# A change to a kernel

A Trainium2 kernel in raw Bass. Each change is traced through the code before it is run; then its result is given, and at the end why.

## The inputs

The reference program's inputs, by name, type and shape:

~~~text
x: float32 [32, 32, 128]
itok_B_0_8: int32 [32]
itok_B_0_2: int32 [32]
condB_tauraws: float32 [32]
cond_256: float32 [32, 32]
condB_bn2: float32 [32]
cond_1024: float32 [32, 128]
itok_B_0_7: int32 [32]
L0_cond_W1: float32 [10, 128, 32]
L0_cond_b1: float32 [10, 32]
L0_cond_W2: float32 [10, 32, 128]
L0_cond_b2: float32 [10, 128]
L0_cond_gamma: float32 [10, 128]
L0_cond_beta: float32 [10, 128]
L0_ffn_w_router: float32 [128, 16]
L0_ffn_w_fc: float32 [16, 128, 64]
L0_ffn_w_gate: float32 [16, 128, 64]
L0_ffn_w_proj: float32 [16, 64, 128]
L1_cond_W1: float32 [128, 32]
L1_cond_b1: float32 [32]
L1_cond_v: float32 [32]
L1_ffn_Wg: float32 [128, 8]
L1_ffn_W1: float32 [8, 128, 512]
L1_ffn_b1: float32 [8, 512]
L1_ffn_W2: float32 [8, 512, 128]
L1_ffn_b2: float32 [8, 128]
L2_cond_tau_ctx: float32 []
L2_cond_Wg: float32 [128, 256]
L2_cond_bg: float32 [128]
L2_cond_Wn1: float32 [32, 128]
L2_cond_bn1: float32 [32]
L2_cond_Wsoma: float32 [128, 128]
L2_cond_bsoma: float32 [128]
L2_cond_Wtemp: float32 [128, 128]
L2_cond_btemp: float32 [128]
L2_cond_Wout: float32 [128, 128]
L2_cond_gamma: float32 [128]
L2_cond_beta: float32 [128]
L2_ffn_U1: float32 [128, 32]
L2_ffn_V1: float32 [32, 512]
L2_ffn_b1: float32 [512]
L2_ffn_U2: float32 [512, 32]
L2_ffn_V2: float32 [32, 128]
L2_ffn_b2: float32 [128]
L3_cond_weight: float32 [8, 128, 128]
L3_cond_bias: float32 [8, 128]
L3_ffn_router_w: float32 [8, 128]
L3_ffn_gate_w: float32 [8, 128, 256]
L3_ffn_gate_b: float32 [8, 256]
L3_ffn_up_w: float32 [8, 128, 256]
L3_ffn_up_b: float32 [8, 256]
L3_ffn_down_w: float32 [8, 256, 128]
L3_ffn_down_b: float32 [8, 128]
~~~

## The kernel

This version passes the check below. Parts that the changes do not touch are left out, as marked.

~~~python
from contextlib import ExitStack
import concourse.bass as bass
from concourse import mybir
F32 = mybir.dt.float32
F32R = mybir.dt.float32r
BF16 = mybir.dt.bfloat16
I32 = mybir.dt.int32
U32 = mybir.dt.uint32
ALU = mybir.AluOpType
ACT = mybir.ActivationFunctionType
X_AXIS = mybir.AxisListType.X
P = 128
B, S, C = 32, 32, 128
N = B * S
TILES = N // P
BPT = P // S
HALF = 512
HALVES = N // HALF
LANGS, ADIM = 10, 32
LCH = (P, P, 64)
E0, H0, CAP = 16, 64, 4
SLOTS = E0 * CAP
E1, FF1 = 8, 512
FCH1 = FF1 // P
TOP1 = N * 2 // E1
RANK_PARTS = P // E1
DENSE1 = 1
SLOT_TILES = TOP1 // P
SPARSE1 = E1 - DENSE1
# ... lines 30 to 37 left out
E3, FF3 = 8, 256
# ... lines 39 to 43 left out
TENSOR_STEPS = [i for i, lag in enumerate(LAG_ORDER) if lag in TENSOR_LAGS]
# ... lines 45 to 50 left out
def lag_bank(i):
    return 2 * (i % 2) if i < 8 else i % 4
def lag_after(i):
# ... lines 54 to 60 stand in the diff
LANG_STEP = P // ADIM
EPS = 1e-5
PACKS = {
    "early": [("pidx", 1), ("eps", 1)],
    "l0_w1": [("w1", LANGS * ADIM), ("b1", 3)],
    "consts": [("ident", P), ("eye32", 32), ("tri_batch", P), ("ones_batch", P), ("tri_all", P),
               ("same_expert", P), ("mask_pre", 32), ("mask_post", 32),
               ("mask_cloze", 32), ("counts", 3), ("iota16", E0), ("iota8", E3),
               ("steps", ROUNDS), ("eye8", 8), ("batch_in_tile", BPT), ("parity", 2), ("lo_w", 1), ("lo_x", 1),
               ("slot_row", 2)],
    "l0_small": [("table", 3 * C), ("w2", 3 * C), ("router", E0)],
# ... lines 72 to 86 left out
WIDTH = {pack: sum(w for _, w in fields) for pack, fields in PACKS.items()}
# ... lines 88 to 91 left out
def program(nc, dram, out):
    ctx = ExitStack()
    with ctx:
        def sb(name, shape, dt=F32):
            return ctx.enter_context(nc.sbuf_tensor(name, shape, dt))
        def sem(name):
            return ctx.enter_context(nc.semaphore(name))
        psum = ctx.enter_context(nc.psum_tensor("psum", [P, 8, HALF], F32))
# ... lines 100 to 103 left out
        pos_dram = nc.dram_tensor("slot_of_token", [E1, N], BF16).ap()
        def field(pack, name):
            at = 0
            for f, w in PACKS[pack]:
                if f == name:
                    return packs[pack][:, at:at + w]
                at += w
            raise KeyError(name)
        ident, eye32, pidx = field("consts", "ident"), field("consts", "eye32"), field("early", "pidx")
        x_tok = sb("x_tok", [P, TILES, C])
        x_ch = sb("x_ch", [P, N])
# ... lines 115 to 117 left out
        loaded = {name: sem("loaded_" + name) for name in list(WIDTH) + ["slot_no", "ids", "types", "x_ch", "x_ch2", "x_tok"]}
# ... lines 119 to 126 left out
        ones_f = sb("ones_f", [P, P])
        ids_f = sb("ids_f", [P, 3 * B])
        types_f = sb("types_f", [P, TILES])
        lang_h = sb("lang_h", [LANGS, N], BF16)
        with nc.sbuf_tensor("xt_lo", [P, TILES, C], F32R) as xt_lo:
            pass
        with nc.sbuf_tensor("pos_rows_c", [P, N], BF16) as pos_rows_c:
# ... lines 134 to 144 left out
        consts_ready = sem("consts_ready")
        with nc.sbuf_tensor("big", [P, 8 * N], F32) as big:
            pass
        with nc.sbuf_tensor("put_0", [P, SLOT_TILES, N], F32R) as put_0, \
                nc.sbuf_tensor("put_1", [P, SLOT_TILES, N], F32R) as put_1, \
                nc.sbuf_tensor("hid_s", [P, FCH1, TOP1], F32) as hid_s, \
                nc.sbuf_tensor("x_s", [P, 2, 2, TOP1], F32R) as x_s, \
                nc.sbuf_tensor("y_s", [P, 2, 2, SLOT_TILES, C], F32R) as y_s:
# ... lines 153 to 165 left out
        with nc.sbuf_tensor("three", [P, 3 * N], F32) as three:
# ... lines 167 to 171 left out
        with nc.sbuf_tensor("res0", [P, TILES, C], F32) as res0:
# ... lines 173 to 178 left out
        with nc.sbuf_tensor("c0", [P, TILES, C], F32) as c0, \
                nc.sbuf_tensor("c0_ch", [P, N], F32) as c0_ch, \
                nc.sbuf_tensor("lg", [P, TILES, E0], F32) as lg:
# ... lines 182 to 200 left out
        with nc.sbuf_tensor("comb", [P, TILES, 2, E0, CAP], F32) as comb, \
                nc.sbuf_tensor("comb_t", [P, TILES, P], F32) as comb_t:
            pass
        x_rows = sb("x_rows", [P, SPARSE1 * SLOT_TILES, ROW1])
        under_comb = sb("under_comb", [P, 2 * N - SPARSE1 * SLOT_TILES * ROW1])
        slot_in = quarter[0].rearrange("p (e t i c) -> p e t i c", e=E0, t=TILES, i=BPT)
# ... lines 207 to 209 left out
        slot_ch = quarter[3].rearrange("p (t i e c) -> p t i e c", t=TILES, i=BPT, e=E0)
        with nc.sbuf_tensor("slot_out", [P, B // 2, C], F32) as slot_out:
            pass
        with nc.sbuf_tensor("first_hot", [P, TILES, TOP1], F32R) as first_hot:
# ... lines 214 to 220 stand in the diff
        lang_all = big[:, 0:TILES * half_row].rearrange("p (t c) -> p t c", t=TILES)
        lang_rows = lang_all[:, :, 0:3 * C].rearrange("p t (a c) -> p t a c", a=3)
# ... lines 223 to 236 left out
        choice_ready = sem("choice_ready")
        rank_ready = sem("rank_ready")
# ... lines 239 to 257 left out
        soft = mask_tmp
        with nc.sbuf_tensor("soft_e", [P, TILES, S], F32) as soft_e:
# ... lines 260 to 268 stand in the diff
        xtok_pre = sem("xtok_pre")
        xtok_ready = sem("xtok_ready")
# ... lines 271 to 279 left out
        slot_no = sb("slot_no", [P, TOP1])
        slot_no_h = sb("slot_no_h", [P, TOP1], BF16)
        xt_hi = x_hi[:, :].rearrange("p (t c) -> p t c", c=C)
        first_sig = sb("first_sig", [P, TILES, 2], F32R)
        first_gate = sb("first_gate", [P, SLOT_TILES])
# ... lines 285 to 292 left out
        sure = sb("sure", [P, TILES, E1])
        flags_h = sb("flags_h", [P, TILES, 2, E1], BF16)
# ... lines 295 to 301 stand in the diff
        enough_ready = sem("enough_ready")
        count_ready = sem("count_ready")
# ... lines 304 to 308 left out
        pos_stored = sem("pos_stored")
        posrow_loaded = [sem("posrow_loaded_%d" % n) for n in range(3)]
# ... lines 311 to 316 left out
        experts_t = sem("experts_t")
        experts_done = sem("experts_done")
# ... lines 319 to 331 left out
        y1_used = sem("y1_used")
# ... lines 333 to 384 left out
        x2ch_ready = sem("x2ch_ready")
# ... lines 386 to 408 left out
        low2_ready = sem("low2_ready")
        y2_ready = sem("y2_ready")
        x3_ready = sem("x3_ready")
        subj_bias = sb("subj_bias", [P, B])
# ... lines 413 to 419 stand in the diff
        zch_ready = sem("zch_ready")
        lg3_used = sem("lg3_used")
# ... lines 422 to 432 left out
        def _(sp):
            sp.dma_start(ids_i[:, :], dram["ids"]).then_inc(loaded["ids"], 16)
            sp.dma_start(x_ch[:, 0:HALF], dram["x_ch"][:, 0:HALF]).then_inc(loaded["x_ch"], 16)
            for name in ("l0_w1", "early"):
                sp.dma_start(packs[name][:, :], dram[name]).then_inc(loaded[name], 16)
            sp.dma_start(x_ch[:, HALF:N], dram["x_ch"][:, HALF:N]).then_inc(loaded["x_ch2"], 16)
            for name in ("l0_small", "l2_decay"):
                sp.dma_start(packs[name][:, :], dram[name]).then_inc(loaded[name], 16)
            sp.dma_start(x_tok[:, :, :], dram["x"].rearrange("(t p) c -> p t c", p=P)).then_inc(loaded["x_tok"], 16)
            sp.dma_start(packs["consts"][:, :], dram["consts"]).then_inc(loaded["consts"], 16)
            sp.dma_start(types_i[:, :], dram["types"]).then_inc(loaded["types"], 16)
            for h in range(HALVES):
                sp.wait_ge(rows_loaded[h], 64)
# ... lines 446 to 451 stand in the diff
            for name in ("l3_gate", "l3_up"):
                sp.dma_start(packs[name][:, :], dram[name]).then_inc(loaded[name], 16)
# ... lines 454 to 467 stand in the diff
                subject = sp.value_load(ids_i[0:1, 2 * B + b:2 * B + b + 1], min_val=0, max_val=SUBJ - 1)
                sp.dma_start(subj_w[:, b, :], dram["subj_w"][bass.ds(subject, 1), :, :].rearrange("a h o -> (a h) o")
                             ).then_inc(subj_loaded, 16)
            out_v = out.rearrange("b s c -> (b s) c").rearrange("(t p) c -> p t c", p=P)
            for h in range(HALVES):
                sp.wait_ge(y3_used, 2 * E3 + h + 1)
                sp.dma_start(out_v[:, 4 * h:4 * h + 4, :], x_tok[:, 4 * h:4 * h + 4, :]).then_inc(stored, 16)
            sp.wait_ge(stored, 32)
        @block.gpsimd
        def _(pool):
# ... lines 478 to 482 left out
            pool.wait_ge(langtok_ready, BPT)
# ... lines 484 to 487 left out
            pool.wait_ge(loaded["early"], 16)
            nc.gpsimd.memset(ones_f[:, :], 1.0)
            pool.wait_ge(loaded["consts"], 16)
# ... lines 491 to 493 left out
            nc.gpsimd.tensor_scalar(subj_b[:, :], ids_f[0:SUBJ, 2 * B:3 * B], pidx[0:SUBJ, :], None, ALU.is_equal).then_inc(consts_ready, 1)
# ... lines 495 to 499 left out
            def split1(e):
                if e == 0:
                    pool.wait_ge(loaded["l1_w1"], 16)
# ... lines 503 to 505 left out
                elif e >= 2:
                    pool.wait_ge(ups_ready, 2 * (e - 1 - DENSE1))
# ... lines 508 to 526 left out
            pool.wait_ge(loaded["types"], 16)
# ... lines 528 to 532 left out
            for k, name in enumerate(("mask_pre", "mask_post", "mask_cloze")):
# ... lines 534 to 538 left out
                    chain(nc.gpsimd.tensor_scalar(seen[:, :], type_sel[:, k, :], count, None, ALU.mult))
                    continue
                nc.gpsimd.tensor_tensor(mask_tmp[:, :, :], mask, sel, ALU.mult)
# ... lines 542 to 549 stand in the diff
            pool.wait_ge(alpha_ready, 1)
            lags(0)
            pool.wait_ge(xlo_ready, 2)
# ... lines 553 to 555 left out
            def gather_rows(n):
# ... lines 557 to 559 left out
                for s in range(SLOT_TILES):
# ... lines 561 to 572 left out
            pool.wait_ge(loaded["l2_all"], 16)
            pool.wait_ge(ysplit_ready, SPARSE1)
# ... lines 575 to 591 left out
            pool.wait_ge(loaded["l3_gate"], 16)
            pool.wait_ge(loaded["l3_up"], 16)
# ... lines 594 to 599 left out
        def _(pe):
            mm, tr = nc.tensor.matmul, nc.tensor.transpose
# ... lines 602 to 611 left out
            pe.wait_ge(loaded["l0_w1"], 16)
            w1, w2 = field("l0_w1", "w1"), field("l0_small", "w2")
            for h in range(HALVES):
                cols = slice(h * HALF, (h + 1) * HALF)
                pe.wait_ge(loaded[("x_ch", "x_ch2")[h]], 16)
                for k, rows in enumerate(LCH):
                    dst = psum[0:rows, 3 * h + k, :]
                    mm(dst, w1[:, k * P:k * P + rows], x_ch[:, cols], start=True, stop=True).then_inc(ad_ready, 1)
            pe.wait_ge(loaded["l0_small"], 16)
# ... lines 621 to 629 left out
            pe.wait_ge(loaded["consts"], 16)
# ... lines 631 to 655 left out
            for t in range(TILES):
                for i in range(BPT):
                    rows = slice(i * S, (i + 1) * S)
                    last = mm(psum[:, i, t * SLOTS:(t + 1) * SLOTS], c0[rows, t, :],
                              disp[rows, t, :, :].rearrange("p e c -> p (e c)"), start=True, stop=True,
                              tile_position=(i * S, 0))
            last.then_inc(gather_ready, 1)
            def comb_turns(h):
                pe.wait_ge(comb_ready, 1)
                for t in range(4 * h, 4 * h + 4):
                    for a in range(2):
                        last = mm(psum[a * SLOTS:(a + 1) * SLOTS, 5 + h, (t % 4) * P:(t % 4 + 1) * P],
                                  comb[:, t, 0, :, :].rearrange("p e c -> p (e c)"), ident, start=True, stop=True,
                                  tile_position=(0, a * SLOTS))
# ... lines 670 to 726 left out
            pe.wait_ge(loaded["l1_small"], 16)
# ... lines 728 to 750 left out
            def up1(u):
# ... lines 752 to 756 left out
                mm_split(psum[:, u % 3, :], e % 2, k * P, slice(h * HALF, (h + 1) * HALF)).then_inc(up1_ready, 1)
            def downs0(first, last):
                for i in range(first, last):
                    t, k = i // FCH1, i % FCH1
                    if i == 0:
                        pe.wait_ge(loaded["l1_w2"], 16)
                        pe.wait_ge(hid1_ready, 5)
                    if i == 3:
                        pe.wait_ge(hid1_ready, UNITS)
                    if i == 16:
                        pe.wait_ge(ptok_ready, 4)
                    ins = mm(psum[:, DOWN_BANKS[t // 4], (t % 4) * C:(t % 4 + 1) * C], hid[:, 1, k, t * P:(t + 1) * P],
                             field("l1_w2", "w2")[:, k * C:(k + 1) * C], start=(k == 0), stop=(k == FCH1 - 1))
                    if i % 16 == 15:
                        ins.then_inc(y1_ready, 1)
# ... lines 772 to 775 left out
            for r in range(ROUNDS):
# ... lines 777 to 787 left out
                elif r == 4:
                    downs0(0, 3)
                    pe.wait_ge(hid1_ready, 7)
                    for t in range(TILES):
                        last = tr(psum[:, (2, 0)[t // 4], (t % 4) * P:(t % 4 + 1) * P],
                                  pool_ch[:, t * P:(t + 1) * P], ident)
                        if t % 4 == 3:
                            last.then_inc(ptokt_ready, 1)
                elif r == 5:
                    pe.wait_ge(hid1_ready, UNITS)
                    for t in range(TILES):
                        if t == 4:
                            pe.wait_ge(lrow_done, 3)
                        last = tr(psum[:, (1, 7)[t // 4], (t % 4) * P:(t % 4 + 1) * P],
                                  x_lo[:, t * P:(t + 1) * P].bitcast(F32), ident)
# ... lines 803 to 815 stand in the diff
            wide = 2 * E1
            for t in range(TILES):
# ... lines 818 to 821 left out
                    mm(psum[:, 7, 0:wide], tri_all_h[:, :], flags[:, 0:wide], start=False, stop=False)
                    mm(psum[:, 7, wide:TILES * wide], tri_all_h[:, :], flags[:, wide:TILES * wide], start=False, stop=False)
# ... lines 824 to 833 stand in the diff
                for part, src in enumerate((xt_hi, xt_lo)):
                    for t in range(TILES):
                        if part == 0:
                            pe.wait_ge(pos_ready, t + 2)
                        last = mm(psum[:, (TURN_BANKS[0], 1)[part], 0:TOP1], src[:, t, :], first_hot[:, t, :],
                                  start=(t == 0), stop=(t == TILES - 1))
# ... lines 840 to 861 stand in the diff
                    last = tr(psum[:, TURN_BANKS[n % 2], s * P:(s + 1) * P], x_rows[:, n * SLOT_TILES + s, 0:C], ident)
                last.then_inc(xst_ready, 1)
            def ups1(n):
                e = DENSE1 + n
                pe.wait_ge(w_split, e + 1)
                pe.wait_ge(xshi_ready, n + 1)
                if n == 0:
                    pe.wait_ge(y1_used, 1)
# ... lines 870 to 881 left out
            def downs1(n):
# ... lines 883 to 886 left out
                for s in range(SLOT_TILES):
                    for k in range(FCH1):
                        at = (e * FCH1 + k) * C
                        last = mm(psum[:, OUT_BANKS[n % 2], s * C:(s + 1) * C], hid_s[:, k, s * P:(s + 1) * P],
                                  field("l1_w2", "w2")[:, at:at + C], start=(k == 0), stop=(k == FCH1 - 1))
                last.then_inc(ys_ready, 1)
            def scatter1(n):
                pe.wait_ge(ysplit_ready, n + 1)
                pe.wait_ge(put_ready, n + 1)
                for h in range(HALVES):
                    for s in range(SLOT_TILES):
# ... lines 898 to 904 stand in the diff
                        last.then_inc(x2t_ready, 1)
# ... lines 906 to 926 stand in the diff
            turn_slots(2)
            scatter1(0)
            downs1(1)
            for n in range(2, SPARSE1):
                ups1(n)
                if n + 1 < SPARSE1:
# ... lines 933 to 935 left out
            scatter1(SPARSE1 - 1)
            l2 = lambda name: field("l2_all", name)
            halves = [slice(h * HALF, (h + 1) * HALF) for h in range(HALVES)]
            for h, cols in enumerate(halves):
                pe.wait_ge(x2ch_ready, h + 1)
                mm(psum[h * HN2:(h + 1) * HN2, 4, :], l2("wn1"), x_ch[:, cols], start=True, stop=True,
                   tile_position=(0, h * HN2)).then_inc(net_pre, 1)
# ... lines 943 to 952 left out
            for h, cols in enumerate(halves):
                pe.wait_ge(mod_sig, h + 1)
                mm(psum[:, 6 + h, :], l2("wsoma"), x_ch[:, cols], start=True, stop=True).then_inc(net_pre, 1)
# ... lines 956 to 990 left out
            def carried():
                pe.wait_ge(carry_done, 7)
                for g in range(8):
                    for a in range(4):
                        c = a * D2 + 4 * g
                        dst = psum[a * D2:(a + 1) * D2, 4, :].rearrange("p (r c) -> p r c", c=D2)[:, :, 4 * g:4 * g + 4]
                        last = mm(dst, state[:, :, 8 * a + g], carry_w[:, :, c:c + 4], start=True, stop=True,
                                  tile_position=(0, a * D2))
# ... lines 999 to 1062 left out
            pe.wait_ge(loaded["l3_small"], 16)
# ... lines 1064 to 1089 left out
            pe.wait_ge(loaded["l3_down"], 16)
# ... lines 1091 to 1094 left out
            def up3(u):
# ... lines 1096 to 1102 left out
                mm_split(psum[:, u % 2, :], e % 2, k * P, halves[h]).then_inc(g3_ready, 1)
                if u >= 2:
                    pe.wait_ge(hid3_ready, u - 1)
                mm_split(psum[:, 2 + u % 2, :], e % 2, FF3 + k * P, halves[h]).then_inc(u3_ready, 1)
            def down3(e, h):
# ... lines 1108 to 1111 left out
                for t in range(4 * h, 4 * h + 4):
                    for k in range(FCH3):
                        at = (e * FCH3 + k) * C
# ... lines 1115 to 1117 left out
            for e in range(E3):
                for u in range(e * UNITS3, (e + 1) * UNITS3):
                    up3(u)
                if e == 1:
                    pe.wait_ge(gate3_ready, 1)
                    for t in range(TILES):
                        last = tr(psum[0:E3, 6 + t // 4, (t % 4) * P:(t % 4 + 1) * P], gate3[:, t, :], ident)
                        if t % 4 == 3:
                            last.then_inc(experts_t, 1)
                if e >= 1:
# ... lines 1128 to 1134 stand in the diff
                            last = mm(psum[:, 4 + h, (t % 4) * C:(t % 4 + 1) * C], gate3_t[:, t * P:(t + 1) * P],
                                      field("l3_small", "down_b")[0:E3, :], start=True, stop=True)
                        last.then_inc(y3_ready, 1)
            down3(E3 - 1, 0)
            down3(E3 - 1, 1)
        @block.scalar
        def _(act):
            for h in range(HALVES):
                for k, rows in enumerate(LCH):
                    act.wait_ge(ad_ready, 3 * h + k + 1)
                    nc.scalar.activation(ad_hid[0:rows, k, h * HALF:(h + 1) * HALF], psum[0:rows, 3 * h + k, :],
                                         ACT.Relu, bias=field("l0_w1", "b1")[0:rows, k:k + 1]
                                         ).then_inc(adrelu_ready, 1)
            act.wait_ge(loaded["l2_decay"], 16)
# ... lines 1149 to 1168 left out
            nc.scalar.activation(lag_f[:, 0, :], psum[:, 5, 0:C], ACT.Copy).then_inc(lag0_ready, 1)
# ... lines 1170 to 1193 left out
            halves = [slice(h * HALF, (h + 1) * HALF) for h in range(HALVES)]
            for h, cols in enumerate(halves):
                act.wait_ge(attn_ready, h + 1)
                nc.scalar.activation(attn[:, cols], psum[0:ADIM, 4 + h, :], ACT.Tanh,
                                     bias=field("l1_small", "b1c")[0:ADIM, :]).then_inc(attn_done, 1)
            for h in range(HALVES):
# ... lines 1200 to 1203 left out
                nc.scalar.activation(x_tok[:, 4 * h:4 * h + 4, :], psum[:, h, :].rearrange("p (t c) -> p t c", c=C),
                                     ACT.Copy).then_inc(xtok_ready, 1)
# ... lines 1206 to 1209 left out
            for h, cols in enumerate(halves):
                act.wait_ge((poolch_act, poolch_dve)[h], 1)
                nc.scalar.activation(x_hi[:, cols], pool_ch[:, cols], ACT.Copy).then_inc(xhi_ready, 1)
            units = [(e, k, h) for e in range(DENSE1) for k in range(FCH1) for h in range(HALVES)]
            UNITS = FCH1 * HALVES
            for h, cols in enumerate(halves):
                act.wait_ge(attn_ready, h + 3)
                nc.scalar.activation(lrow[:, cols], psum[0:E1, 4 + h, :], ACT.Copy).then_inc(lrow_done, 1)
# ... lines 1218 to 1222 left out
            for h in range(HALVES):
                tiles = slice(4 * h, 4 * h + 4)
                src = psum[:, (2, 0)[h], :].rearrange("p (t c) -> p t c", c=C)
                act.wait_ge(ptokt_ready, h + 1)
                nc.scalar.activation(rows_out[:, tiles, 0:C], src, ACT.Copy).then_inc(ptok_ready, 1)
                nc.scalar.activation(xt_hi[:, tiles, :], src, ACT.Copy).then_inc(ptok_ready, 1)
            for h in range(HALVES):
                act.wait_ge(ptokt_ready, h + 3)
                nc.scalar.activation(xt_lo[:, 4 * h:4 * h + 4, :], psum[:, (1, 7)[h], :].rearrange("p (t c) -> p t c", c=C),
                                     ACT.Copy).then_inc(ptok_ready, 1)
            act.wait_ge(lrow_done, 3)
            nc.scalar.activation(rows_out[:, :, C:ROW1], ltok[:, :, :], ACT.Sigmoid).then_inc(sig1_ready, 1)
# ... lines 1235 to 1243 stand in the diff
                    act.wait_ge(ups_ready, 2 * (n - 1))
# ... lines 1245 to 1250 stand in the diff
                    if k == 0 and n >= 1:
                        act.wait_ge(ys_ready, n)
# ... lines 1253 to 1263 stand in the diff
                    act.wait_ge(choice_ready, 4)
                if n >= 2:
                    act.wait_ge(put_used, n - 1)
                for s in range(SLOT_TILES):
                    gate = slot_gate(n, s)
                    nc.scalar.activation(y_s[:, n % 2, 0, s, :], psum[:, OUT_BANKS[n % 2], s * C:(s + 1) * C],
                                         ACT.Copy, scale=gate).then_inc(yhi_ready, 1)
                if n == 0:
                    slots_hi(1)
# ... lines 1273 to 1279 stand in the diff
            for h in range(HALVES):
                act.wait_ge(mod_pre, h + 1)
# ... lines 1282 to 1284 left out
            for h, cols in enumerate(halves):
                act.wait_ge(wg_pre, h + 1)
                nc.scalar.activation(gated[:, cols], psum[:, h, :], ACT.Sigmoid, bias=l2("bg")).then_inc(wg_ready, 1)
            for h, cols in enumerate(halves):
# ... lines 1289 to 1296 left out
            nc.scalar.activation(mod_tok, psum[:, 5, 0:4 * D2], ACT.Copy).then_inc(carry_done, 1)
# ... lines 1298 to 1327 left out
            for h, cols in enumerate(halves):
                act.wait_ge(low_pre, h + 3)
                nc.scalar.activation(low2[:, cols], psum[:, 4 + h, :], ACT.Copy).then_inc(low2_ready, 1)
            for h in range(HALVES):
                act.wait_ge(z_ready, h + 1)
                nc.scalar.activation(z_tok[:, 4 * h:4 * h + 4, :], psum[:, h, :].rearrange("p (t c) -> p t c", c=C),
                                     ACT.Copy).then_inc(ztok_ready, 1)
            for h in range(HALVES):
                act.wait_ge(xtok_pre, h + 3)
                nc.scalar.activation(x_tok[:, 4 * h:4 * h + 4, :], psum[:, 6 + h, :].rearrange("p (t c) -> p t c", c=C),
                                     ACT.Copy).then_inc(xtok_ready, 1)
            for h, cols in enumerate(halves):
                act.wait_ge(zch_ready, h + 1)
                nc.scalar.activation(x_hi[:, cols], z_ch[:, cols], ACT.Copy).then_inc(xhi_ready, 1)
            act.wait_ge(rest_ready, 4)
            nc.scalar.activation(ex[:, :, 0:E3], prob[:, :, 0:E3], ACT.Exp).then_inc(exp_ready, 1)
            units3 = [(e, k, h) for e in range(E3) for k in range(FCH3) for h in range(HALVES)]
            for u, (e, k, h) in enumerate(units3):
# ... lines 1346 to 1348 left out
                nc.scalar.activation(silu3[:, u % 2, :], psum[:, u % 2, :], ACT.Silu,
                                     bias=field("l3_small", "gate_b")[:, e * FCH3 + k:e * FCH3 + k + 1]
# ... lines 1351 to 1357 stand in the diff
        def _(dve):
            steps = [0]
            ts, tt = nc.vector.tensor_scalar, nc.vector.tensor_tensor
            stt, red = nc.vector.scalar_tensor_tensor, nc.vector.tensor_reduce
# ... lines 1362 to 1377 left out
            dve.wait_ge(loaded["ids"], 16)
            chain(nc.vector.tensor_copy(ids_f[:, :], ids_i[:, :]))
            for j in range(BPT):
                rows = slice(j * S, (j + 1) * S)
                ts(lang_tok[rows, :], ids_f[rows, j:B:BPT], 2.0, None, ALU.mult).then_inc(langtok_ready, 1)
# ... lines 1383 to 1389 left out
            dve.wait_ge(loaded["l2_decay"], 16)
# ... lines 1391 to 1397 left out
            def residual0(h):
                tiles = slice(4 * h, 4 * h + 4)
                dve.wait_ge(loaded["x_tok"], 16)
# ... lines 1401 to 1441 left out
            first_best(lg, top1, hot1, iota16, E0).then_inc(choice_ready, 1)
            dve.wait_ge(choice_ready, 1)
            chain(stt(rest[:, :, :].rearrange(flat), oh1_h[:, :], NEG, lg[:, :, :].rearrange(flat),
                      ALU.mult, ALU.add))
            first_best(rest, top2, hot2, iota16, E0).then_inc(choice_ready, 1)
            tt(rest[:, :, :], lg[:, :, :], bc(top1[:, :], 2, E0), ALU.subtract).then_inc(rest_ready, 1)
            dve.wait_ge(choice_ready, 2)
# ... lines 1449 to 1514 left out
            nc.vector.tensor_copy(pool_ch[:, HALF:2 * HALF].rearrange("p (t i s) -> p i t s", t=4, i=BPT),
                                  psum[:, 0:BPT, 0:P].rearrange("p i (t s) -> p i t s", s=S)).then_inc(poolch_dve, 1)
# ... lines 1517 to 1525 left out
            for r in range(ROUNDS):
                width = 2 * BOUND / 16.0 ** (r + 1)
                if r == 0:
# ... lines 1529 to 1533 left out
                    ts(enough_h[:, :], hits[:, 1:2], hits[:, 0:1], float(TOP1), ALU.add, ALU.is_ge).then_inc(enough_ready, 1)
                else:
                    chain(ts(above_row, psum[:, 4:6, :], thr[:, :], None, ALU.is_ge, ALU.add, accum_out=hits[:, 0:1]))
                    ts(enough_h[:, :], hits[:, 0:1], float(TOP1), None, ALU.is_ge).then_inc(enough_ready, 1)
# ... lines 1538 to 1562 left out
            tt(flags_h[:, :, 0, :], flags_h[:, :, 0, :], flags_h[:, :, 1, :], ALU.subtract).then_inc(choice_ready, 1)
# ... lines 1564 to 1566 left out
            dve.wait_ge(choice_ready, 3)
            dve.wait_ge(rank_ready, 2)
# ... lines 1569 to 1575 left out
            tt(pos[:, :, :], tie_no[:, :, :], chosen[:, :, :], ALU.mult).then_inc(pos_ready, 1)
            dve.wait_ge(pos_ready, 1)
            for t in range(TILES):
                ts(first_hot[:, t, :], slot_no_h[:, :], pos[:, t, DENSE1:DENSE1 + 1], None, ALU.is_equal).then_inc(pos_ready, 1)
            tt(gate1[:, :, :], chosen[:, :, :], sig1, ALU.mult).then_inc(gate1_ready, 1)
            dve.wait_ge(gate1_ready, 1)
            def output1(e, h):
                dve.wait_ge(y1_ready, 2 * e + h + 1)
                if e >= 1:
                    dve.wait_ge(y1_used, 2 * (e - 1) + h + 1)
                bank = DOWN_BANKS[h]
                for t in range(4 * h, 4 * h + 4):
                    last = stt(x_tok[:, t, :], psum[:, bank, (t % 4) * C:(t % 4 + 1) * C], gate1[:, t, e:e + 1],
                               x_tok[:, t, :], ALU.mult, ALU.add)
                last.then_inc(y1_used, 1)
            def find_slots(n):
# ... lines 1592 to 1602 stand in the diff
                    cols = slice(s * P, s * P + N - P)
                    last = ts(put1[n % 2][:, s, cols], pos_rows[n][:, cols], field("consts", "slot_row")[:, s:s + 1],
                              None, ALU.is_equal)
                last.then_inc(put_ready, 1)
            def slots_lo(n):
                if n == 0:
                    dve.wait_ge(xst_ready, 1)
                    nc.vector.tensor_copy(x_s[:, 0, 1, :], psum[:, 1, 0:TOP1]).then_inc(xslo_ready, 1)
                    return
                dve.wait_ge(xshi_ready, n + 1)
                tt(x_s[:, n % 2, 1, :], psum[:, TURN_BANKS[n % 2], 0:TOP1], x_s[:, n % 2, 0, :].bitcast(F32),
                   ALU.subtract).then_inc(xslo_ready, 1)
            def gated_rest(n):
                dve.wait_ge(yhi_ready, SLOT_TILES * (n + 1))
                for s in range(SLOT_TILES):
                    gate = slot_gate(n, s)
                    last = stt(y_s[:, n % 2, 1, s, :], psum[:, OUT_BANKS[n % 2], s * C:(s + 1) * C], gate,
# ... lines 1620 to 1631 stand in the diff
            dve.wait_ge(choice_ready, 4)
            gated_rest(0)
            slots_lo(1)
            make_put(1)
            for n in range(1, SPARSE1):
                if n + 3 < SPARSE1:
                    find_slots(n + 3)
                if n + 1 < SPARSE1:
                    slots_lo(n + 1)
                gated_rest(n)
                if n + 1 < SPARSE1:
                    make_put(n + 1)
            halves = [slice(h * HALF, (h + 1) * HALF) for h in range(HALVES)]
            dve.wait_ge(loaded["l2_all"], 16)
# ... lines 1646 to 1650 left out
            for h, cols in enumerate(halves):
                dve.wait_ge(x2ch_ready, h + 1)
# ... lines 1653 to 1678 left out
            for i, lag in enumerate(LAG_ORDER):
# ... lines 1680 to 1697 left out
                if i < 8:
                    part = PIECES2 // 2
# ... lines 1700 to 1817 left out
def layouts(inputs):
    import numpy as np
    f = {k: np.asarray(v) for k, v in inputs.items()}
    def rows(a, n=P):
# ... lines 1822 to 1836 left out
    fields = {
# ... lines 1838 to 1859 left out
        "l1_small": {
            "w1c": f["L1_cond_W1"], "b1c": col(f["L1_cond_b1"]), "v": col(f["L1_cond_v"]),
            "router": np.tile(f["L1_ffn_Wg"], (1, RANK_PARTS)), "b1": cols(f["L1_ffn_b1"]),
# ... lines 1863 to 1890 left out
        for (name, width), part in zip(names, parts):
# ... lines 1892 to 1897 left out
    arrays["slot_no"] = np.tile(1 + np.arange(TOP1, dtype=np.float32), (P, 1))
# ... lines 1899 to 1903 left out
def kernel(**inputs):
# ... lines 1905 to 1908 left out
    dram = {name: nc.dram_tensor("in_" + name, a.shape, mybir.dt.from_np(a.dtype), kind="ExternalInput").ap()
# ... lines 1910 to 1914 left out
~~~

## The check

Each version is built for the chip and then run in the instruction-level simulator with its race detector on. The run must end, and the outputs must be finite and agree with the reference within bounds. A version can fail by a data race, a semaphore race, a deadlock, NaN or inf, wrong values, a read of memory that it has not written, or a refusal by the build. The simulator fills memory that was never written with NaN and refuses most reads of bytes that still belong to an earlier tile. The race detector takes semaphore waits and drains, with what follows from them, as order. Queue order serves between TensorE's matmuls and transposes, except in the row-tile case below; on another engine it does not order a compute instruction's write after an earlier compute instruction's read, whatever the distance. It also counts as data races, when nothing orders them, two engines on one PSUM bank and 32-partition quadrant, reads included; two matmuls from different row tiles of one tiling mode into one bank and quadrant; and two Pool instructions in which different Q7 cores both read or both write the same 16 partitions, the cores being counted from each operand's start partition. A wait on an engine's compute instruction covers its earlier compute instructions. Most reads of SBUF or PSUM bytes last written under another tensor's name are refused, padding included.

## Change 1, to the kernel above

~~~diff
--- before.py
+++ after.py
@@ -54,7 +54,7 @@
     if i < 8:
         return i - 1
     return (7, 7, 8, 8)[i - 8] if i < 12 else i - 3
-FILLERS = {"first inputs": 40, "layer 0 norm": 72, "layer 0 router": 10, "slot rows": 16, "expert choice": 45, "dispatch": 34, "slots": 6, "rows": 20, "softmax": 38,
+FILLERS = {"first inputs": 40, "layer 0 norm": 72, "layer 0 router": 10, "slot rows": 16, "expert choice": 45, "dispatch": 34, "slots": 6, "rows": 6, "softmax": 38,
            "sum over lags": 19, "layer 2 norm": 50, "modulation": 7, "gated rows": 16, "layer 3 router": 6}
 NEG = -1.0e30
 FAR = -(2.0 ** 100)
@@ -214,7 +214,7 @@
             pass
         pos_rows_a = sb("pos_rows_a", [P, 4, N], BF16)
         pos_rows = [pos_rows_a[:, 0, :]] + [pos_rows_b[:, n, :] for n in range(2)] + [pos_rows_a[:, n, :] for n in (1, 2, 3)] + [pos_rows_c[:, :]]
-        pos_t = lang_h[0:E1, :]
+        pos_t = sb("pos_t", [TILES * E1, P], BF16)
         slot_want = sb("slot_want", [P, 8], BF16)
         slot_index = sb("slot_index", [P, SPARSE1, 8], U32)
         half_row = WIDTH["l0_small"] // 2
@@ -260,9 +260,16 @@
             pass
         sig1 = rows_out[:, :, C:ROW1]
         under_soft = sb("under_soft", [P, TILES * E1])
-        gate1 = sb("gate1", [P, TILES, E1])
+        gates_all = sb("gates_all", [P, N])
+        gate_pad = gates_all[:, 0:TILES * S].rearrange("p (t e) -> p t e", e=S)
+        gate1 = gate_pad[:, :, 0:E1]
+        gate_pad_t = gates_all[:, TILES * S:TILES * S + HALVES * P]
+        first_rows = gates_all[0:2, N - TOP1:N]
+        bias_rows = sb("bias_rows", [P, C])
+        SUM_BANKS = (1, 0)
         chosen = sb("chosen", [P, TILES, E1])
-        pos = sb("pos", [P, TILES, E1])
+        pos_by_expert = sb("pos_by_expert", [P, E1 * TILES])
+        pos = pos_by_expert[:, :].rearrange("p (e t) -> p t e", t=TILES)
         rmax = sb("rmax", [P, TILES])
         rden = sb("rden", [P, TILES])
         pool_ch = sb("pool_ch", [P, N])
@@ -295,7 +302,6 @@
         tied = sb("tied", [P, TILES, E1])
         tie_no = sb("tie_no", [P, TILES, E1])
         room = sb("room", [P, E1])
-        gate1_t = sb("gate1_t", [E1, N])
         hid = big[:, :].rearrange("p (a k n) -> p a k n", a=2, k=FCH1)
         lrow_done = sem("lrow_done")
         ltok_ready = sem("ltok_ready")
@@ -413,7 +419,7 @@
         z_ch = decay
         z_tok = pool_ch[:, :].rearrange("p (t c) -> p t c", c=C)
         gate3 = sb("gate3", [P, TILES, E3])
-        gate3_t = gate1_t
+        gate3_t = gates_all[0:E3, :]
         silu3 = hid[:, 1, 0, :].rearrange("p (k n) -> p k n", k=2)
         z_ready = sem("z_ready")
         ztok_ready = sem("ztok_ready")
@@ -446,6 +452,10 @@
             for name in ("l0_gatefc", "l0_proj", "l1_small"):
                 sp.dma_start(packs[name][:, :], dram[name]).then_inc(loaded[name], 16)
             sp.dma_start(slot_no[:, :], dram["slot_no"]).then_inc(loaded["slot_no"], 16)
+            at = WIDTH["l1_small"] - C
+            for k in range(BPT):
+                sp.dma_start(bias_rows[k * S:(k + 1) * S, :], dram["l1_small"][0:S, at:at + C]
+                             ).then_inc(loaded["slot_no"], 16)
             for name in ("l1_w1", "l1_w2", "l2_all", "l3_small", "l3_down"):
                 sp.dma_start(packs[name][:, :], dram[name]).then_inc(loaded[name], 16)
             sp.wait_ge(proj_ready, 4)
@@ -454,14 +464,15 @@
             sp.wait_ge(ptok_ready, 2 * HALVES)
             sp.wait_ge(sig1_ready, 1)
             sp.dma_start(rows_dram.rearrange("(t p) c -> p t c", p=P), rows_out[:, :, :]).then_inc(rows_stored, 16)
-            sp.wait_ge(experts_done, 2)
-            sp.dma_start(pos_dram, pos_t[:, :]).then_inc(pos_stored, 16)
+            sp.wait_ge(experts_done, 1)
+            sp.dma_start(pos_dram.rearrange("e (t p) -> (e t) p", p=P), pos_t[:, :]).then_inc(pos_stored, 16)
             sp.wait_ge(pos_stored, 16)
-            for n in list(range(1, SPARSE1)) + [0]:
-                if n == 3:
+            for n in [1, 2, 0] + list(range(3, SPARSE1)):
+                if n == 0:
                     sp.wait_ge(rank_ready, 3)
+                    sp.wait_ge(posrow_loaded[0], 16)
                 sp.dma_start(pos_rows[n], pos_dram[DENSE1 + n:DENSE1 + n + 1, :].to_broadcast([P, N])
-                             ).then_inc(posrow_loaded[n - 1 if n in (1, 2) else 2], 16)
+                             ).then_inc(posrow_loaded[(0, 0, 1, 2)[min(n, 3)]], 16)
             sp.wait_ge(loaded["ids"], 16)
             sp.wait_ge(ups_ready, 2 * SPARSE1)
             for b in range(B):
@@ -542,8 +553,9 @@
                 chain(nc.gpsimd.tensor_scalar(seen_tmp[:, :], type_sel[:, k, :], count, None, ALU.mult))
                 nc.gpsimd.tensor_tensor(mask_add[:, :, :], mask_add[:, :, :], mask_tmp[:, :, :], ALU.add)
                 chain(nc.gpsimd.tensor_tensor(seen[:, :], seen[:, :], seen_tmp[:, :], ALU.add))
-            pool.wait_ge(loaded["slot_no"], 16)
+            pool.wait_ge(loaded["slot_no"], 16 * (BPT + 1))
             nc.gpsimd.tensor_copy(slot_no_h[:, :], slot_no[:, :])
+            nc.gpsimd.memset(gate_pad[:, :, :], 0.0)
             nc.gpsimd.memset(mask_tmp[:, :, :], 0.0).then_inc(consts_ready, 1)
             split1(0)
             split1(1)
@@ -803,13 +815,15 @@
                         if t % 4 == 3:
                             last.then_inc(ptokt_ready, 1)
                     downs0(3, 5)
+                elif r == 6:
+                    downs0(5, 10)
                 else:
-                    downs0(5 * (r - 5), 5 * (r - 4))
+                    downs0(10, 12)
             pe.wait_ge(enough_ready, ROUNDS + 1)
             tr(psum[:, 6, 0:E1], best_thr[0:E1, :].to_broadcast([E1, P]), ident[0:E1, 0:E1])
             pe.wait_ge(enough_ready, ROUNDS + 2)
             tr(psum[:, 6, E1:2 * E1], best_end[0:E1, :].to_broadcast([E1, P]), ident[0:E1, 0:E1]).then_inc(count_ready, 1)
-            downs0(15, 19)
+            downs0(12, 19)
             pe.wait_ge(choice_ready, 3)
             pe.wait_ge(ptok_ready, 6)
             flags = flags_h[:, :, :, :].rearrange("p t a e -> p (t a e)")
@@ -824,10 +838,7 @@
             last.then_inc(rank_ready, 1)
             downs0(19, 25)
             pe.wait_ge(pos_ready, 1)
-            for t in range(TILES):
-                last = tr(psum[0:E1, 5 + t // 4, (t % 4) * P:(t % 4 + 1) * P], pos[:, t, :], ident)
-                if t % 4 == 3:
-                    last.then_inc(experts_t, 1)
+            tr(psum[0:TILES * E1, 5, 0:P], pos_by_expert[:, :], ident).then_inc(experts_t, 1)
             downs0(25, 32)
             def first_slots():
                 pe.wait_ge(ptok_ready, 6)
@@ -840,22 +851,27 @@
                 last.then_inc(xst_ready, 1)
             def first_gates():
                 pe.wait_ge(lrow_done, 4)
-                for s in range(SLOT_TILES):
-                    for t in range(TILES):
-                        last = mm(psum[:, 7, 2 * s:2 * s + 2], first_hot[:, t, s * P:(s + 1) * P], first_sig[:, t, :],
-                                  start=(t == 0), stop=(t == TILES - 1))
+                pe.wait_ge(experts_done, 1)
+                for t in range(TILES):
+                    last = mm(psum[0:2, 5, 0:TOP1], first_sig[:, t, :], first_hot[:, t, :], start=(t == 0),
+                              stop=(t == TILES - 1))
                 last.then_inc(rank_ready, 1)
             def gate_rows():
                 pe.wait_ge(gate1_ready, 1)
-                pe.wait_ge(choice_ready, 4)
-                for t in range(TILES):
-                    if t == 4:
-                        pe.wait_ge(experts_done, 1)
-                    last = tr(psum[0:E1, (7, 5)[t // 4], (t % 4) * P:(t % 4 + 1) * P], gate1[:, t, :], ident)
-                    if t % 4 == 3:
-                        last.then_inc(experts_t, 1)
+                for h in range(HALVES):
+                    last = tr(psum[:, 7, h * P:(h + 1) * P], gate_pad[:, 4 * h:4 * h + 4, :].rearrange("p t e -> p (t e)"),
+                              ident)
+                last.then_inc(experts_t, 1)
+            def first_gate_cols():
+                pe.wait_ge(experts_done, 3)
+                for s in range(SLOT_TILES):
+                    last = mm(psum[:, 5, s:s + 1], first_rows[:, s * P:(s + 1) * P], ones_f[0:2, 0:1], start=True,
+                              stop=True)
+                last.then_inc(rank_ready, 1)
             def turn_slots(n):
                 pe.wait_ge(xrows_loaded[(n - 1) % 3], 16 * SLOT_TILES * ((n - 1) // 3 + 1))
+                if n == 1:
+                    pe.wait_ge(choice_ready, 4)
                 if n >= 2:
                     pe.wait_ge(xslo_ready, n - 1)
                 for s in range(SLOT_TILES):
@@ -898,7 +914,7 @@
                         at = max(s * P, h * HALF)
                         end = min(s * P + N - P, (h + 1) * HALF)
                         for part in range(2):
-                            last = mm(psum[:, h, at - h * HALF:end - h * HALF], y_s[:, n % 2, part, s, :],
+                            last = mm(psum[:, SUM_BANKS[h], at - h * HALF:end - h * HALF], y_s[:, n % 2, part, s, :],
                                       put1[n % 2][:, s, at:end], start=False,
                                       stop=(n == SPARSE1 - 1 and s == SLOT_TILES - 1 and part == 1))
                     if n == SPARSE1 - 1:
@@ -906,21 +922,27 @@
                     elif h == 1:
                         last.then_inc(put_used, 1)
             pe.wait_ge(loaded["l2_all"], 16)
-            def others1(h):
-                if h == 0:
-                    pe.wait_ge(experts_done, 4)
-                    pe.wait_ge(y1_used, 2 * DENSE1)
-                mm(psum[:, h, :], field("l1_small", "b2")[0:E1, :], gate1_t[:, h * HALF:(h + 1) * HALF],
-                   start=True, stop=False)
+            def sums_so_far(h):
+                pe.wait_ge(y1_used, h + 1)
                 for t in range(4 * h, 4 * h + 4):
-                    mm(psum[:, h, (t % 4) * P:(t % 4 + 1) * P], x_tok[:, t, :], ident, start=False, stop=False)
+                    mm(psum[:, SUM_BANKS[h], (t % 4) * P:(t % 4 + 1) * P], x_tok[:, t, :], ident, start=(t % 4 == 0),
+                       stop=False, is_transpose=True)
+            def gated_bias(h):
+                pe.wait_ge(experts_done, 2)
+                for k in range(BPT):
+                    rows = slice(k * S, (k + 1) * S)
+                    mm(psum[:, SUM_BANKS[h], k * P:(k + 1) * P], bias_rows[rows, :], gate_pad_t[rows, h * P:(h + 1) * P],
+                       start=False, stop=False, tile_position=(k * S, 0))
             first_slots()
             first_gates()
+            gate_rows()
             ups1(0)
-            gate_rows()
-            others1(0)
+            sums_so_far(0)
+            gated_bias(0)
+            first_gate_cols()
+            sums_so_far(1)
+            gated_bias(1)
             downs1(0)
-            others1(1)
             keep_warm("rows", 7)
             turn_slots(1)
             ups1(1)
@@ -1128,7 +1150,7 @@
                     down3(e - 1, 0)
                     down3(e - 1, 1)
                 if e == 2:
-                    pe.wait_ge(experts_done, 6)
+                    pe.wait_ge(experts_done, 5)
                     for h in range(HALVES):
                         pe.wait_ge(y3_used, 2 + h + 1)
                         for t in range(4 * h, 4 * h + 4):
@@ -1235,9 +1257,8 @@
             act.wait_ge(sig1_ready, 1)
             nc.scalar.activation(first_sig[:, :, 0:1], rows_out[:, :, C + DENSE1:C + DENSE1 + 1], ACT.Copy
                                  ).then_inc(sig1_ready, 1)
-            for h, cols in enumerate(halves):
-                act.wait_ge(experts_t, h + 1)
-                nc.scalar.activation(pos_t[0:E1, cols], psum[0:E1, 5 + h, :], ACT.Copy).then_inc(experts_done, 1)
+            act.wait_ge(experts_t, 1)
+            nc.scalar.activation(pos_t[:, :], psum[0:TILES * E1, 5, 0:P], ACT.Copy).then_inc(experts_done, 1)
             def slots_hi(n):
                 act.wait_ge(xst_ready, n + 1)
                 if n >= 2:
@@ -1245,6 +1266,10 @@
                 nc.scalar.activation(x_s[:, n % 2, 0, :], psum[:, TURN_BANKS[n % 2], 0:TOP1], ACT.Copy
                                      ).then_inc(xshi_ready, 1)
             slots_hi(0)
+            act.wait_ge(experts_t, 2)
+            nc.scalar.activation(gate_pad_t[:, :], psum[:, 7, 0:HALVES * P], ACT.Copy).then_inc(experts_done, 1)
+            act.wait_ge(rank_ready, 3)
+            nc.scalar.activation(first_rows[:, :], psum[0:2, 5, 0:TOP1], ACT.Copy).then_inc(experts_done, 1)
             for n in range(SPARSE1):
                 for k in range(FCH1):
                     act.wait_ge(ups_ready, 2 * n + k // 2 + 1)
@@ -1253,11 +1278,7 @@
                     at = (DENSE1 + n) * FCH1 + k
                     nc.scalar.activation(hid_s[:, k, :], psum[:, 3 + k // 2, (k % 2) * TOP1:(k % 2 + 1) * TOP1],
                                          ACT.Gelu, bias=field("l1_small", "b1")[:, at:at + 1]).then_inc(hids_ready, 1)
-                if n == 0:
-                    for h, cols in enumerate(halves):
-                        act.wait_ge(experts_t, h + 3)
-                        nc.scalar.activation(gate1_t[:, cols], psum[0:E1, (7, 5)[h], :], ACT.Copy).then_inc(experts_done, 1)
-                elif n + 1 < SPARSE1:
+                if 0 < n < SPARSE1 - 1:
                     slots_hi(n + 1)
                 act.wait_ge(ys_ready, n + 1)
                 if n == 0:
@@ -1273,7 +1294,7 @@
             l2 = lambda name: field("l2_all", name)
             for h, cols in enumerate(halves):
                 act.wait_ge(x2t_ready, h + 1)
-                nc.scalar.activation(x_ch[:, cols], psum[:, h, :], ACT.Copy).then_inc(x2ch_ready, 1)
+                nc.scalar.activation(x_ch[:, cols], psum[:, SUM_BANKS[h], :], ACT.Copy).then_inc(x2ch_ready, 1)
             act.wait_ge(net_pre, 2)
             act.wait_ge(net_ready, 1)
             nc.scalar.activation(net, psum[0:2 * HN2, 4, :], ACT.Gelu, bias=net_b).then_inc(net_ready, 1)
@@ -1351,7 +1372,7 @@
                                      ).then_inc(silu3_ready, 1)
                 if u == 2 * FCH3 * HALVES - 1:
                     for a in range(2):
-                        act.wait_ge(experts_t, a + 5)
+                        act.wait_ge(experts_t, a + 3)
                         nc.scalar.activation(gate3_t[:, halves[a]], psum[0:E3, 6 + a, :], ACT.Copy
                                              ).then_inc(experts_done, 1)
         @block.vector
@@ -1592,11 +1613,11 @@
                 if n in (1, 2):
                     dve.wait_ge(posrow_loaded[n - 1], 16)
                 else:
-                    dve.wait_ge(posrow_loaded[2], 16 * (SPARSE1 - 2))
+                    dve.wait_ge(posrow_loaded[2], 16 * (SPARSE1 - 3))
                 nc.vector.max_index(slot_index[:, n, :], slot_want[:, :], pos_rows[n]).then_inc(index_ready, 1)
             def make_put(n):
                 if n == 0:
-                    dve.wait_ge(posrow_loaded[2], 16 * (SPARSE1 - 2))
+                    dve.wait_ge(posrow_loaded[0], 32)
                 if n >= 2:
                     dve.wait_ge(put_used, n - 1)
                 for s in range(SLOT_TILES):
@@ -1620,12 +1641,11 @@
                                y_s[:, n % 2, 0, s, :].bitcast(F32), ALU.mult, ALU.subtract)
                 last.then_inc(ysplit_ready, 1)
             output1(0, 0)
+            slots_lo(0)
             output1(0, 1)
-            slots_lo(0)
-            dve.wait_ge(rank_ready, 3)
-            red(first_gate[:, :], psum[:, 7, 0:2 * SLOT_TILES].rearrange("p (s a) -> p s a", a=2), X_AXIS, ALU.add
-                ).then_inc(choice_ready, 1)
             find_slots(1)
+            dve.wait_ge(rank_ready, 4)
+            nc.vector.tensor_copy(first_gate[:, :], psum[:, 5, 0:SLOT_TILES]).then_inc(choice_ready, 1)
             find_slots(2)
             find_slots(3)
             make_put(0)
~~~

### Trace

**Step 1. The hunks in order.**
- FILLERS "rows" goes from 20 to 6.
- `pos_t` becomes its own bf16 [64, 128] tensor.
- `gates_all` [128, 1024] holds `gate_pad` (columns 0:256), `gate_pad_t` (256:512) and `first_rows` (rows 0:2, 768:1024). `bias_rows`, `SUM_BANKS = (1, 0)` and `pos_by_expert` are new.
- `gate1_t` goes and `gate3_t` becomes `gates_all[0:E3, :]`.
- SP: four `bias_rows` DMAs on `loaded["slot_no"]`, the position store waits `experts_done` 1, row loads are reordered over `posrow_loaded`.
- Pool: waits `slot_no` 80 and memsets `gate_pad`.
- PE: `downs0` is split 5:10, 10:12, 12:19. There is one position transpose in bank 5. `first_gates` goes to bank 5, `gate_rows` to bank 7, `first_gate_cols` to bank 5. `turn_slots(1)` waits `choice_ready` 4. Scatter uses `SUM_BANKS`, and `sums_so_far` and `gated_bias` replace `others1`. The wait for `gate3_t` becomes 5.
- ACT: one `pos_t` copy, `gate_pad_t` and `first_rows` copies, `x_ch` from `SUM_BANKS`, `gate3` waits from 3.
- DVE: `posrow_loaded` values, `slots_lo(0)` before `output1(0, 1)`, `first_gate` copied from bank 5.

**Step 2. Position layout.** `pos` is the "p t e" view of `(e t)`, so `pos[:, t, e]` is column 8e+t. The transpose puts that on partition 8e+t, and the store view `"e (t p) -> (e t) p"` has row 8e+t. With `TILES` = `E1` = 8 the shapes are 64 by 128 on both sides, so each row arrives at its place.

**Step 3. Row loads.** Can a wait be met by mixed increments? Order is n = 1, 2, 0, 3, 4, 5, 6. The index is 0 for n=1, 1 for n=2, 0 for n=0 and 2 for the rest. Before n=0, SP runs `sp.wait_ge(posrow_loaded[0], 16)`, so the second set of 16 begins only after the first is full. `find_slots(1)` waits 16, `make_put(0)` waits 32, and n = 3..6 give 64 = 16·(7−3). The counts agree.

**Step 4. `slot_no` semaphore.** There are five DMAs, 80 in total, and `16 * (BPT + 1)` = 80 is the full sum. The `gate_pad` memset lies before `mask_tmp`'s memset, whose `consts_ready` covers it. DVE's own wait for `slot_no_h` is in left-out lines. Whether `b2` is the last field of `l1_small`, as `WIDTH["l1_small"] - C` needs, is also left out.

**Step 5. `experts_t`, `experts_done`, `rank_ready`.** `experts_t`: 1 positions, 2 gates, 3 and 4 for `gate3`; ACT waits 1, 2, then `a + 3`. `experts_done`: 1 `pos_t`, 2 `gate_pad_t`, 3 `first_rows`, 4 and 5 `gate3_t`; PE waits 1, 2, 3, then 5. `rank_ready` 3 is `first_gates` and 4 is `first_gate_cols`. PE runs first_slots, first_gates, gate_rows, ups1(0). ACT serves `experts_t` 1, xst, `experts_t` 2, `rank_ready` 3 in the same order. DVE reaches `rank_ready` 4 after `find_slots(1)`, which needs only `experts_done` 1 through SP. No cycle shows.

**Step 6. Bank 5.** ACT reads it for `pos_t`; `first_gates` waits `experts_done` 1. ACT reads `[0:2, 5, 0:256]` after `rank_ready` 3; `first_gate_cols` waits `experts_done` 3. DVE copies after `rank_ready` 4 and `turn_slots(1)` waits `choice_ready` 4. Whether `downs1(0)` could use bank 5 depends on `OUT_BANKS`, which is not printed.

**Step 7. Bank 1 and bank 0.** `sums_so_far(0)` writes bank 1 after `y1_used` 1, while `slots_lo(0)` reads bank 1 on DVE after that increment. Does anything order them? `ups1(0)` lies between and its matmuls read the low part of `x_s`; its `xslo_ready` wait would be in left-out lines. `sums_so_far(1)` waits `y1_used` 2. Not decided by print, but not needed below.

The transposes there are fp32 with `start=(t % 4 == 0)`. The first clears the bank's bits, and the next three find clear bits and overwrite. The Trainium skill's PSUM page says an fp32 transpose does set its bits, so later adds land on the sums.

**Step 8. First gates.** Two rows, high and low, of 256 columns come from `first_sig` as stationary. `first_rows[:, s*P:(s+1)*P]` against `ones_f[0:2, 0:1]` sums both onto 128 partitions, columns 0 and 1. The second `start=True` clears bits and not data. The values are right.

**Step 9. `gated_bias`.** The lines are:
`mm(psum[:, SUM_BANKS[h], k * P:(k + 1) * P], bias_rows[rows, :], gate_pad_t[rows, h * P:(h + 1) * P], start=False, stop=False, tile_position=(k * S, 0))`.
For h=0:
- k=0: rows 0:32, row tile 0, output bank 1, all 128 partitions, columns 0:128.
- k=1: rows 32:64, row tile 32, same bank 1, all four quadrants, columns 128:256.
- k=2 and k=3: row tiles 64 and 96, same bank, columns 256:384 and 384:512.

The arithmetic is right: rows 32k+e of `gate_pad_t` hold expert e of tile 4h+k. Is there order between k=0 and k=1? The only wait is `pe.wait_ge(experts_done, 2)` before the loop; none sits inside it and no increment follows any of the four. Queue order on TensorE serves except across row tiles of one tiling mode that write one bank and quadrant, and these are four different row tiles of the 32-row mode.

Do disjoint columns help? No. The PSUM page of the Trainium skill states that different row tiles may not access one bank at the same time, and that two TensorE writes from different row tiles of one mode into one bank and quadrant raise `PSUM_COLLISION`. The check counts exactly this pair. The older gather loop, also with `tile_position=(i * S, 0)`, writes `psum[:, i, ...]`, one bank for each row tile. The new loop has lost that separation. h=1 repeats it in bank 0.

**Step 10. Remaining places.** `gate3_t` over `gates_all` is written by ACT after `experts_t` 3, long after PE's reads of `gate_pad_t` and `first_rows`. `scatter1` and ACT's `x_ch` copy use the same `SUM_BANKS[h]`. The `downs0` ranges 3:5, 5:10, 10:12, 12:19 leave no gap.

**Step 11. Weighing.** The counts, layout and deadlock questions close as far as printed; `OUT_BANKS`, the `xslo_ready` wait and the place of `b2` remain unseen. The four-row-tile writes into one bank in `gated_bias(0)` are unordered on every schedule and come before any output comparison. The forecast is that the race detector reports a data race on PSUM bank 1 there.

Verdict before the run: it fails with a data race (chance of passing: 6 in 100).

### Result

The version failed with a data race.

~~~text
PsumBankConflict: PSUM bank conflict (core 0): PE WRITE(psum) and the earlier PE WRITE(psum) both use PSUM bank 1, partitions 0-31, and nothing orders them: the earlier instruction is PE instruction #646 and engine PE is only synchronized with PE instructions through #629. PSUM collision: two Tensor Engine matmuls from different row tiles (stationary operands at SBUF partitions 0 and 32, tiling mode 32x128) write the same PSUM bank quadrant (partitions 0-127 and 0-127) without ordering. The PE array runs different row tiles of one tiling mode concurrently; on trn2 this is NRT error 1004 (PSUM_COLLISION) at 4 or more fp32 columns per matmul and silently wrong sums at 1-2 columns.
Prior Instruction I-1571 :  PE Matmult wait:S[experts_done]>=2 out=[dt.float32@psum_set+512:[[4096, 128], [1, 128]]] in=[dt.float32@gates_all_set+256:[[1024, 32], [1, 128]], dt.float32@bias_rows_set:[[128, 32], [1, 128]]] start_tensor_calc=False stop_tensor_calc=False tile_size=(32, 128) tile_position=(0, 0) 
Current Instruction I-1572 :  PE Matmult out=[dt.float32@psum_set+640:[[4096, 128], [1, 128]]] in=[dt.float32@gates_all_set+33024:[[1024, 32], [1, 128]], dt.float32@bias_rows_set+4096:[[128, 32], [1, 128]]] start_tensor_calc=False stop_tensor_calc=False tile_size=(32, 128) tile_position=(32, 0) 
~~~

## Trying a fix

Step 9 found it: `gated_bias(0)` sends its four 32-row tiles into bank 1 with no order between them. The message's pair, I-1571 and I-1572, is k=0 and k=1, at stationary partitions 0 and 32. A repair must complete each matmul before the next starts; `gated_bias(1)` in bank 0 needs the same.

~~~diff
--- before.py
+++ after.py
@@ -268,4 +268,5 @@
         bias_rows = sb("bias_rows", [P, C])
         SUM_BANKS = (1, 0)
+        bias_turn = sem("bias_turn")
         chosen = sb("chosen", [P, TILES, E1])
         pos_by_expert = sb("pos_by_expert", [P, E1 * TILES])
@@ -932,6 +933,8 @@
                 for k in range(BPT):
                     rows = slice(k * S, (k + 1) * S)
+                    if k >= 1:
+                        pe.wait_ge(bias_turn, BPT * h + k)
                     mm(psum[:, SUM_BANKS[h], k * P:(k + 1) * P], bias_rows[rows, :], gate_pad_t[rows, h * P:(h + 1) * P],
-                       start=False, stop=False, tile_position=(k * S, 0))
+                       start=False, stop=False, tile_position=(k * S, 0)).then_inc(bias_turn, 1)
             first_slots()
             first_gates()
~~~

Each matmul increments `bias_turn`, and k=1 to 3 wait for 1 to 3 in the first half and 5 to 7 in the second, so every row tile follows the completed one before it. The waits look back only, so no deadlock arises. One more semaphore is needed. Remaining risks are a bank 5 conflict through the unprinted `OUT_BANKS`, the place of `b2`, and wrong sums that the race hid; these look moderate. Chance of passing: 80 in 100.

The patched version passed the check.

The run confirms that the waits on `bias_turn` remove the race and that the outputs agree; the patched version was not run on a chip. The patch cures the fault and gives up the overlap of row tiles within a half. "A repair must complete each matmul" is too strong: separate banks or one row tile would also do. "Every row tile follows" is false for k=0 of the second half, which has no `bias_turn` wait but uses another bank.

## Why change 1 failed

The rule that decides is in the check and on the Trainium skill's PSUM page: queue order does not separate TensorE writes from different row tiles of one mode, and disjoint columns of one bank do not help. Before the change, `others1` added the bias with one matmul over `[0:E1, :]`, a single row tile. On a chip the fault is real: matmuls this wide raise the collision error.

The trace in hindsight. Step 9 decided it. One statement in step 5 is false: ACT does not serve the signals in the order in which PE issues them. PE runs `first_gates` (`rank_ready` 3) before `gate_rows` (`experts_t` 2), while ACT waits for `experts_t` 2 first. The slip is harmless, because `gate_rows` waits for `gate1_ready` and not for ACT's copy of `first_rows`.

Steps 4, 6 and 7 left four points to unprinted lines: DVE's wait for `slot_no_h`, the place of `b2`, `OUT_BANKS`, and the `xslo_ready` wait between DVE's bank 1 read and `sums_so_far(0)`. The patched version leaves all of these as they were and passed, so the check found no fault there. The failing run stopped before the repeat that the trace gave for h=1 in bank 0; the patched loop covers both halves.

To carry over. When matmuls of one tiling mode have different row positions in `tile_position`, check that no two of them write the same PSUM bank and 32-partition quadrant, or that a semaphore wait or a drain orders those that do; disjoint columns of one bank and queue order are not enough.
